# A change to a kernel

A Trainium2 kernel in Tile. Each change is traced through the code before it is run; then its result is given, and at the end why.

## The inputs

From the reference program:

~~~python
kernel_name = 'mk_seq_postln_d1_jaxref_r4_c9e7ab'
_drawn_inputs = setup_inputs
def setup_inputs(seed: int=0):
    np.random.seed(seed)
    _w = jnp.asarray
    def _L0_attn_setup():
        import jax, jax.numpy as jnp
        import numpy as np
        B, T, D_MODEL, D_STATE = (8, 512, 256, 64)
        key = jax.random.key(seed)
        ks = jax.random.split(key, 11)
        def lecun(k, shape):
            fan_in = shape[0]
            return jax.random.normal(k, shape, jnp.float32) / jnp.sqrt(jnp.float32(fan_in))
        return {'x': jax.random.normal(ks[0], (B, T, D_MODEL), jnp.float32), 'W_in': lecun(ks[1], (D_MODEL, D_STATE)), 'b_in': jnp.zeros((D_STATE,), jnp.float32), 'W_gate': lecun(ks[2], (D_MODEL, D_MODEL)), 'b_gate': jnp.zeros((D_MODEL,), jnp.float32), 'A': lecun(ks[3], (D_STATE, D_STATE)), 'Bm': lecun(ks[4], (D_STATE, D_STATE)), 'C': lecun(ks[5], (D_MODEL, D_STATE)), 'D': lecun(ks[6], (D_MODEL, D_STATE)), 'W_out': lecun(ks[7], (D_MODEL, D_MODEL)), 'b_out': jnp.zeros((D_MODEL,), jnp.float32)}
    _L0_attn_in = _L0_attn_setup()
    def _L0_ffn_setup():
        import jax, jax.numpy as jnp
        import numpy as np
        def _binarize(w):
            alpha = jax.lax.stop_gradient(jnp.mean(jnp.abs(w), axis=1, keepdims=True))
            bw = alpha * jnp.sign(w)
            return w + jax.lax.stop_gradient(bw - w)
        key = jax.random.key(seed)
        k1, k2, k3, k4, k5 = jax.random.split(key, 5)
        D, H = (256, 1024)
        x = jax.random.normal(k1, (64, 196, D), dtype=jnp.float32)
        w1 = jax.random.normal(k2, (H, D), dtype=jnp.float32) * 0.02
        b1 = jax.random.normal(k3, (H,), dtype=jnp.float32) * 0.02
        w2 = jax.random.normal(k4, (D, H), dtype=jnp.float32) * 0.02
        b2 = jax.random.normal(k5, (D,), dtype=jnp.float32) * 0.02
        return {'x': x, 'w1': w1, 'b1': b1, 'w2': w2, 'b2': b2}
    _L0_ffn_in = _L0_ffn_setup()
    _d = {'L0_attn_x': _L0_attn_in['x'], 'L0_attn_W_in': _L0_attn_in['W_in'], 'L0_attn_b_in': _L0_attn_in['b_in'], 'L0_attn_W_gate': _L0_attn_in['W_gate'], 'L0_attn_b_gate': _L0_attn_in['b_gate'], 'L0_attn_A': _L0_attn_in['A'], 'L0_attn_Bm': _L0_attn_in['Bm'], 'L0_attn_C': _L0_attn_in['C'], 'L0_attn_D': _L0_attn_in['D'], 'L0_attn_W_out': _L0_attn_in['W_out'], 'L0_attn_b_out': _L0_attn_in['b_out'], 'L0_ffn_w1': _L0_ffn_in['w1'], 'L0_ffn_b1': _L0_ffn_in['b1'], 'L0_ffn_w2': _L0_ffn_in['w2'], 'L0_ffn_b2': _L0_ffn_in['b2']}
    _x0 = _d['L0_attn_x']
    _d['L0_attn_x'] = jax.random.normal(jax.random.fold_in(jax.random.key(seed), 1), (2, 4096, 256), dtype=_x0.dtype)
    del _x0
    return _d
def setup_inputs(seed=0):
    import zlib
    import numpy as np
    out = dict(_drawn_inputs(seed))
    spreads = {'L0_attn_b_in': (0.0, 0.52), 'L0_attn_b_gate': (0.0, 0.727), 'L0_attn_b_out': (0.0, 0.1)}
    factors = {'L0_ffn_b1': 8.0, 'L0_ffn_b2': 2.923}
    for name, (base, spread) in spreads.items():
        noise = np.random.default_rng([zlib.crc32(name.encode()), seed]).standard_normal(out[name].shape)
        drawn = base * np.exp(spread * noise) if base else spread * noise
        out[name] = jnp.asarray(drawn.astype(out[name].dtype))
    for name, factor in factors.items():
        out[name] = (out[name] * factor).astype(out[name].dtype)
    return out
~~~

## The kernel

This version passes the check below.

~~~python
from contextlib import ExitStack
import concourse.bass as bass
import concourse.tile as tile
from concourse import mybir
from concourse._compat import with_exitstack
from concourse.masks import make_identity
FP = mybir.dt.float32
FR = mybir.dt.float32r
I32 = mybir.dt.int32
AF = mybir.ActivationFunctionType
ALU = mybir.AluOpType
AX = mybir.AxisListType
PSUM = bass.MemoryType.PSUM
P = 128
B, T, DM, S, H = 2, 4096, 256, 64, 1024
KD = DM // P
KH = H // P
SEG = 64
L = T // SEG
WARM = 48
N = 512
W = B * SEG
SPC = N // W
NC = L // SPC
TB = N // P
EPS = 1e-5
TOL = 2.0**-20
TGB = 9
XTB = 8
EARLY = 500
TOP, LOW = slice(0, S), slice(S, P)
@with_exitstack
def gated_recurrence_then_binary_ffn(
    ctx: ExitStack,
    tc: tile.TileContext,
    x: bass.AP,
    xT: bass.AP,
    W_in_AB: bass.AP,
    biases: bass.AP,
    W_gate: bass.AP,
    CD: bass.AP,
    W_out: bass.AP,
    b_out: bass.AP,
    w1: bass.AP,
    w1T: bass.AP,
    w2T: bass.AP,
    b2: bass.AP,
    out: bass.AP,
):
    nc = tc.nc
    cp = ctx.enter_context(tc.tile_pool(name="const", bufs=1))
    xp = ctx.enter_context(tc.tile_pool(name="xin", bufs=2))
    wk = ctx.enter_context(tc.tile_pool(name="work", bufs=2))
    sm = ctx.enter_context(tc.tile_pool(name="small", bufs=4))
    p_s = ctx.enter_context(tc.tile_pool(name="p_s", bufs=1, space=PSUM))
    p_m = ctx.enter_context(tc.tile_pool(name="p_m", bufs=1, space=PSUM))
    p_1 = ctx.enter_context(tc.tile_pool(name="p_1", bufs=3, space=PSUM))
    p_2 = ctx.enter_context(tc.tile_pool(name="p_2", bufs=1, space=PSUM))
    st = cp.tile([P, L + 1, B, SEG], FP, name="st")
    h_of, u_of = st[TOP], st[LOW]
    wab = cp.tile([P, KD * S + P], FP, name="wab")
    w_in = [wab[:, bass.ts(k, S)] for k in range(KD)]
    ab = wab[:, KD * S :]
    cd = cp.tile([P, DM], FP, name="cd")
    w_gate = cp.tile([P, KD, DM], FP, name="w_gate")
    w_out = cp.tile([P, KD, DM], FP, name="w_out")
    sg1 = cp.tile([P, KD, H], FR, name="sg1")
    sg2 = cp.tile([P, KH, DM], FR, name="sg2")
    bias_c = cp.tile([P, 1 + KD + KH], FP, name="bias_c")
    bin_c = bias_c[:, 0:1]
    b1_c = bias_c[:, 1 + KD :]
    bg_c = cp.tile([P, KD], FP, name="bg_c")
    al1 = cp.tile([P, KH], FP, name="al1")
    al2 = wk.tile([P, 2, DM], FP, tag="hlo", name="al2", bufs=3)
    bo_r = cp.tile([P, DM], FP, name="bo_r")
    b2_r = cp.tile([P, DM], FP, name="b2_r")
    al2_r = cp.tile([P, DM], FP, name="al2_r")
    ident = cp.tile([P, P], FP, name="ident")
    ones = cp.tile([P, P], FP, name="ones")
    neg_half = cp.tile([P, TB], FP, name="neg_half")
    cnt = cp.tile([P, 2], FP, name="cnt")
    flag = cp.tile([1, 1], I32, name="flag")
    flag_f = cp.tile([1, 1], FP, name="flag_f")
    x_tiles = {}
    def load_xT(c, pieces=1):
        x_tiles[c] = xp.tile([P, KD, N], FP, tag="xt", name=f"xt{c}", bufs=XTB)
        for k in range(pieces):
            cut = slice(k * KD // pieces, (k + 1) * KD // pieces)
            nc.sync.dma_start(out=x_tiles[c][:, cut, :], in_=xT[c][:, cut, :])
    FIRST = (L - WARM) // SPC
    nc.gpsimd.memset(ones, 1.0)
    nc.gpsimd.memset(ab[:, S:], 0.0)
    nc.scalar.dma_start(out=wab[:, : KD * S + S], in_=W_in_AB)
    load_xT(FIRST, KD)
    nc.scalar.dma_start(out=bias_c, in_=biases)
    nc.sync.dma_start(out=w_gate, in_=W_gate)
    nc.gpsimd.memset(h_of[:, L - WARM, :, :], 0.0)
    nc.gpsimd.memset(h_of[:, 0, :, 0:1], 0.0)
    nc.gpsimd.memset(cnt, 0.0)
    nc.gpsimd.memset(neg_half, -0.5)
    make_identity(nc, ident)
    nc.scalar.activation(flag_f, neg_half[0:1, 0:1], AF.Gelu)
    nc.vector.tensor_scalar(bg_c, bias_c[:, 1 : 1 + KD], 0.5, None, ALU.mult)
    def u_of_chunks(*chunks):
        n = N * len(chunks) // 2
        parts = [(chunks[0], 0), (chunks[1], 0) if len(chunks) == 2 else (chunks[0], 1)]
        ps = p_1.tile([P, N], FP, tag="h", name=f"ps_u{chunks[0]}")
        for k in range(KD):
            for (c, i), r in zip(parts, (LOW, TOP)):
                nc.tensor.matmul(
                    ps[r, :n],
                    w_in[k],
                    x_tiles[c][:, k, bass.ts(i, n)],
                    start=k == 0,
                    stop=k == KD - 1,
                    skip_group_check=True,
                )
        for (c, i), r in zip(parts, (LOW, TOP)):
            to = u_of[:, bass.ds(c * SPC + i * n // W, n // W)].rearrange("p j b k -> p (j b k)")
            if r is TOP and c == FIRST:
                nc.scalar.activation(to, ps[r, :n], AF.Identity, bias=bin_c[r, :])
            else:
                nc.vector.tensor_scalar(to, ps[r, :n], bin_c[r, :], None, ALU.add)
        have_u.update(chunks)
        yield
    p_h = p_s.tile([P, W], FP, name="ps_s")
    def idle_products(n):
        for _ in range(n):
            nc.tensor.matmul(p_h, ones, ones, start=True, stop=True)
    def steps(j):
        nc.tensor.matmul(p_h, ab, st[:, j].rearrange("p b k -> p (b k)"), start=True, stop=True)
        nc.scalar.activation(h_of[:, j + 1].rearrange("p b k -> p (b k)"), p_h[TOP, :], AF.Tanh)
    def first_states():
        nc.scalar.copy(h_of[:, 0, :, 1:SEG], h_of[:, L, :, 0 : SEG - 1])
    def compare():
        d = cp.tile([S, B, SEG - 1], FP, name="d")
        nc.vector.tensor_sub(d, h_of[:, L, :, 0 : SEG - 1], h_of[:, 0, :, 1:SEG])
        yield
        nc.vector.tensor_mul(d, d, d)
        yield
        nc.vector.tensor_scalar(d, d, TOL * TOL, None, ALU.is_le)
        yield
        nc.vector.tensor_reduce(cnt[TOP, 0:1], d, AX.XY, ALU.add)
        yield
    def count():
        ps = p_1.tile([P, N], FP, tag="h", name="ps_cnt")
        nc.tensor.matmul(ps[0:1, 0:1], ones[:, 0:1], cnt[:, 0:1], start=True, stop=True)
        nc.vector.tensor_copy(flag, ps[0:1, 0:1])
    def load_weights():
        nc.sync.dma_start(out=cd, in_=CD)
        nc.sync.dma_start(out=w_out, in_=W_out)
        nc.sync.dma_start(out=bo_r, in_=b_out.partition_broadcast(P))
        nc.sync.dma_start(out=b2_r, in_=b2.partition_broadcast(P))
    def halve_weights():
        nc.vector.tensor_scalar(w_out, w_out, 0.5, None, ALU.mult)
        nc.vector.tensor_scalar(bo_r, bo_r, 0.5, None, ALU.mult)
    def signs(dst, src, nm):
        for i in range(2):
            neg = wk.tile([P, N], FP, tag="xlo", name=f"neg{nm}_{i}")
            nc.vector.tensor_scalar(neg, src[:, bass.ts(i, N)], 0.0, None, ALU.is_lt)
            nc.vector.scalar_tensor_tensor(
                dst[:, bass.ts(i, N)], src[:, bass.ts(i, N)], 0.0, neg, ALU.is_gt, ALU.subtract
            )
    w_tiles = {}
    def load_w(n):
        half = bass.ts(n % 2, KH // 2)
        if n < 2:
            t = wk.tile([P, H], FP, tag="h", name=f"w1t{n}")
            nc.sync.dma_start(out=t, in_=w1T[:, n, :])
            t2 = wk.tile([P, KH // 2, DM], FP, tag="xhi", name=f"w1n{n}")
            nc.sync.dma_start(out=t2, in_=w1[:, half, :])
            w_tiles[n] = t, t2
        else:
            t = wk.tile([P, KH // 2, DM], FP, tag="h", name=f"w2t{n}")
            nc.sync.dma_start(out=t, in_=w2T[:, half, :])
            w_tiles[n] = t, None
    def prepare_w(n):
        half = bass.ts(n % 2, KH // 2)
        t, t2 = w_tiles[n]
        if n < 2:
            nc.vector.tensor_reduce(al1[:, half], t2, AX.X, ALU.add, apply_absolute_value=True)
            nc.vector.tensor_scalar(al1[:, half], al1[:, half], 1.0 / DM, None, ALU.mult)
            signs(sg1[:, n, :], t, f"a{n}")
        else:
            nc.vector.tensor_reduce(
                al2[:, n % 2, :],
                t.rearrange("p j d -> p d j"),
                AX.X,
                ALU.add,
                apply_absolute_value=True,
            )
            if n == 3:
                nc.vector.tensor_add(al2[:, 0, :], al2[:, 0, :], al2[:, 1, :])
            signs(
                sg2[:, half, :].rearrange("p j d -> p (j d)"),
                t.rearrange("p j d -> p (j d)"),
                f"b{n}",
            )
    def mean_w2():
        ps = p_1.tile([P, N], FP, tag="h", name="ps_al2")
        nc.tensor.matmul(ps[:, :DM], ones, al2[:, 0, :], start=True, stop=True)
        nc.vector.tensor_scalar(al2_r, ps[:, :DM], 1.0 / H, None, ALU.mult)
        yield
    class Stats:
        def __init__(self, r, name):
            self.r, self.name = r, name
            self.bs = sm.tile([P, TB, 6], FP, tag="bs", name=f"bs_{name}")
            self.mv = sm.tile([P, TB, 2], FP, tag="mv", name=f"mv_{name}")
            self.rs = sm.tile([P, TB], FP, tag="rs", name=f"rs_{name}")
        def gather(self, blocks):
            for i in blocks:
                nc.vector.bn_stats(self.bs[:, i, :], self.r[:, i, :])
        def merge(self, blocks):
            for i in blocks:
                nc.vector.bn_aggr(self.mv[:, i, :], self.bs[:, i, :])
        def root(self, blocks):
            cut = slice(blocks[0], blocks[-1] + 1)
            rs = self.rs[:, cut]
            nc.vector.tensor_scalar(rs, self.mv[:, cut, 1], EPS, None, ALU.add)
            nc.gpsimd.tensor_tensor(rs, rs, neg_half[:, cut], ALU.pow)
        def shift(self, blocks):
            cut = slice(blocks[0], blocks[-1] + 1)
            self.sh = sm.tile([P, TB], FP, tag="nm", name=f"nm_{self.name}_{blocks[0]}")
            nc.vector.scalar_tensor_tensor(
                self.sh[:, cut], self.mv[:, cut, 0], -1.0, self.rs[:, cut], ALU.mult, ALU.mult
            )
        def apply(self, blocks, engine):
            for i in blocks:
                r, rs = self.r[:, i, :], self.rs[:, i : i + 1]
                if engine is nc.scalar:
                    nc.scalar.activation(r, r, AF.Identity, bias=self.sh[:, i : i + 1], scale=rs)
                else:
                    nc.vector.tensor_scalar(r, r, self.mv[:, i, 0:1], rs, ALU.subtract, ALU.mult)
    def all_stats(r, name):
        st = Stats(r, name)
        for what in (st.gather, st.merge, st.root):
            what(range(TB))
        return st
    waiting = None
    def later(what, *args):
        if waiting is None:
            what(*args)
        else:
            waiting.append((what, args))
            if len(waiting) > 1:
                what, args = waiting.pop(0)
                what(*args)
    def gates(chunks, size, x_of=lambda c: x_tiles[c.c]):
        room = size
        for c in chunks:
            xt_ = x_of(c)
            c.t = wk.tile([P, KD, N], FP, tag="tg", name=f"tg{c.nm}", bufs=TGB)
            for m in range(KD):
                ps = p_1.tile([P, N], FP, tag="h", name=f"ps_g{c.nm}_{m}")
                for k in range(KD):
                    i = 0
                    while i < TB:
                        n = min(room, TB - i)
                        cut = bass.ds(i * P, n * P)
                        nc.tensor.matmul(
                            ps[:, cut],
                            w_gate[:, k, bass.ts(m, P)],
                            xt_[:, k, cut],
                            start=k == 0 and i == 0,
                            stop=k == KD - 1,
                            skip_group_check=True,
                        )
                        i += n
                        room -= n
                        if k == KD - 1 and i == TB:
                            later(c.tanh, m, ps)
                        if room == 0:
                            room = size
                            yield
    class Chunk:
        def __init__(self, c, name, at=lambda a, c: a[c]):
            self.c, self.nm, self.at, self.xt = c, name, at, None
            self.far = False
        def load_x(self):
            self.xt = xp.tile([P, KD, N], FP, tag="xt", name=f"xt_{self.nm}", bufs=XTB)
            nc.sync.dma_start(out=self.xt, in_=self.at(xT, self.c))
        def load_gate_x(self):
            load_xT(self.c)
        def load(self):
            c, nm = self.c, self.nm
            self.hu = xp.tile([P, N], FP, tag="hu", name=f"hu{nm}", bufs=3)
            for r, src in (
                (TOP, h_of[:, bass.ds(c * SPC + 1, SPC)]),
                (LOW, u_of[:, bass.ds(c * SPC, SPC)]),
            ):
                nc.sync.dma_start(out=self.hu[r, :], in_=src.rearrange("p j b k -> p (j b k)"))
        def load_n(self):
            c, nm = self.c, self.nm
            self.xn = xp.tile([P, TB, DM], FP, tag="xn", name=f"xn{nm}", bufs=4)
            nc.sync.dma_start(out=self.xn, in_=self.at(x, c))
        def add_row(self, r, row):
            for i in range(TB):
                nc.gpsimd.tensor_tensor(r[:, i, :], r[:, i, :], row, ALU.add)
        def gate(self):
            yield from gates([self], TB, lambda c: c.xt)
        def tanh(self, m, ps):
            nc.scalar.activation(
                self.t[:, m, :], ps, AF.Tanh, bias=bg_c[:, m : m + 1], scale=0.5
            )
        def mix(self):
            nm, xt_ = self.nm, self.xt
            ps = p_m.tile([P, KD, N], FP, tag="m", name=f"ps_y{nm}")
            for m in range(KD):
                nc.tensor.matmul(
                    ps[:, m, :], cd[:, bass.ts(m, P)], self.hu, start=True, stop=True
                )
                if m < KD - 1:
                    yield
            self.add_row(self.xn, bo_r)
            self.d = wk.tile([P, KD, N], FP, tag="o", name=f"d{nm}", bufs=1)
            nc.vector.tensor_sub(self.d, ps, xt_)
            yield
        def mix_end(self):
            d = self.d
            nc.vector.scalar_tensor_tensor(d, self.t, 1.0, d, ALU.add, ALU.mult)
            yield
            y = self.y = self.t
            nc.vector.scalar_tensor_tensor(y, self.xt, 2.0, d, ALU.mult, ALU.add)
            yield
        def project(self, half, pool=p_m, tag="m"):
            nm = self.nm
            if half == 0:
                self.ps_z = pool.tile([P, TB, DM], FP, tag=tag, name=f"ps_z{nm}")
            last = (half + 1) * TB // 2 - 1
            for i in range(half * TB // 2, last + 1):
                for k in range(KD):
                    nc.tensor.matmul(
                        self.ps_z[:, i, :],
                        self.y[:, k, bass.ts(i, P)],
                        w_out[:, k, :],
                        start=k == 0,
                        stop=k == KD - 1,
                    )
                if i < last:
                    yield
            if half == 1:
                x1 = self.x1 = self.xn
                nc.vector.scalar_tensor_tensor(x1, self.xn, 2.0, self.ps_z, ALU.mult, ALU.add)
                self.st1 = all_stats(x1, f"a{nm}")
            yield
        def shift(self):
            self.st1.shift(range(TB))
            yield
        def norm(self, engine=nc.scalar):
            self.st1.apply(range(TB), engine)
            yield
        def turn(self, apart=False):
            nm = self.nm
            ps = p_m.tile([P, KD, N], FP, tag="m", name=f"ps_t{nm}")
            for k in range(KD):
                for i in range(TB):
                    nc.tensor.transpose(
                        ps[:, k, bass.ts(i, P)], self.x1[:, i, bass.ts(k, P)], ident
                    )
            self.hi = wk.tile([P, KD, N], FR, tag="xhi", name=f"xhi{nm}")
            self.lo = wk.tile([P, KD, N], FR, tag="xlo", name=f"xlo{nm}")
            cuts = [slice(k, k + 1) for k in range(KD)] if apart else [slice(0, KD)]
            for k in cuts:
                nc.scalar.copy(self.hi[:, k, :], ps[:, k, :])
            for k in cuts:
                nc.vector.tensor_sub(self.lo[:, k, :], ps[:, k, :], self.hi[:, k, :].bitcast(FP))
            self.h = {}
            yield
        def blocks(self):
            nm, Q = self.nm, P // 32
            xb = wk.tile([P, DM // 32, TB, 32], FP, tag="xb", name=f"xb{nm}", bufs=1)
            nc.vector.transpose(
                out=xb, in_=self.x1.rearrange("p i (b r) -> p b i r", r=32)
            )
            self.lo = wk.tile([P, KD, N], FR, tag="xlo", name=f"xlo{nm}")
            for a in range(Q):
                for q in range(Q):
                    nc.sync.dma_start(
                        out=self.lo.bitcast(FP)[bass.ts(q, 32), :, bass.ts(a, P)],
                        in_=xb[bass.ts(a, 32), q :: Q, :, :].rearrange("p k i c -> p k (i c)"),
                    )
            yield
        def split(self):
            self.hi = wk.tile([P, KD, N], FR, tag="xhi", name=f"xhi{self.nm}")
            nc.scalar.copy(self.hi, self.lo.bitcast(FP))
            nc.vector.tensor_sub(self.lo, self.lo.bitcast(FP), self.hi.bitcast(FP))
            self.h = {}
            self.far = True
        def rest(self):
            self.add_row(self.x1, b2_r)
            yield
        def up(self, g, apart=False, between=None):
            nm = f"{self.nm}_{g}"
            h = wk.tile([P, 2, N], FP, tag="h", name=f"h{nm}")
            hi = wk.tile([P, 2, N], FR, tag="hhi", name=f"hhi{nm}", bufs=3)
            self.h[g] = h, hi
            for i in range(2):
                j = 2 * g + i
                ps = p_1.tile([P, N], FP, tag="h", name=f"ps_h{nm}_{i}")
                for n, (k, part) in enumerate((k, p) for p in (self.hi, self.lo) for k in range(KD)):
                    nc.tensor.matmul(
                        ps,
                        sg1[:, k, bass.ts(j, P)],
                        part[:, k, :],
                        start=n == 0,
                        stop=n == 2 * KD - 1,
                    )
                to = h[:, i, :]
                if self.far:
                    to = to.rearrange("p (i a c) -> p a i c", a=P // 32, c=32)
                nc.scalar.activation(
                    to,
                    ps.rearrange("p (a i c) -> p a i c", a=P // 32, c=32) if self.far else ps,
                    AF.Gelu,
                    bias=b1_c[:, j : j + 1],
                    scale=al1[:, j : j + 1],
                )
                if i == 0 and between is not None:
                    between()
                if i == 1:
                    for part in range(2) if apart else [slice(0, 2)]:
                        nc.scalar.copy(hi[:, part, :], h[:, part, :])
                yield
        def low(self, g, apart=False):
            h, hi = self.h[g]
            lo = wk.tile([P, 2, N], FR, tag="hlo", name=f"hlo{self.nm}_{g}", bufs=3)
            for i in range(2) if apart else [slice(0, 2)]:
                nc.vector.tensor_sub(lo[:, i, :], h[:, i, :], hi[:, i, :].bitcast(FP))
            self.h[g] = hi, lo
            yield
        def down_tiles(self, apart=False):
            nm = self.nm
            self.ps_o = p_2.tile([P, TB, DM], FP, tag="o", name=f"ps_o{nm}")
            self.banks = [(self.ps_o, tb, tb % 2 == 0) for tb in range(TB)]
            if apart:
                other = p_m.tile([P, TB, DM], FP, tag="m", name=f"ps_p{nm}")
                self.banks = [((self.ps_o, other)[tb % 2], tb // 2 * 2, True) for tb in range(TB)]
        def down_part(self, j, tb):
            ps, i, first = self.banks[tb]
            for part in self.h[j // 2]:
                nc.tensor.matmul(
                    ps[:, i, :],
                    part[:, j % 2, bass.ts(tb, P)],
                    sg2[:, j, :],
                    start=j == 0 and part is self.h[j // 2][0] and first,
                    stop=j == KH - 1 and part is self.h[j // 2][1],
                    skip_group_check=True,
                )
        def scale(self, blocks=range(TB)):
            cut = slice(blocks[0], blocks[-1] + 1)
            if blocks[0] == 0:
                self.o = wk.tile([P, TB, DM], FP, tag="o", name=f"o{self.nm}", bufs=1)
            ps, i, _ = self.banks[blocks[0]]
            row = al2_r.unsqueeze(1).to_broadcast([P, len(blocks), DM])
            nc.vector.tensor_tensor(
                self.o[:, cut, :], ps[:, i : i + len(blocks), :], row, ALU.mult
            )
        def add(self, blocks=range(TB), engine=nc.vector):
            cut = slice(blocks[0], blocks[-1] + 1)
            engine.tensor_tensor(
                self.x1[:, cut, :], self.x1[:, cut, :], self.o[:, cut, :], ALU.add
            )
            yield
        def stats(self):
            self.st2 = all_stats(self.x1, f"b{self.nm}")
            yield
        def store(self, blocks=range(TB), engine=nc.vector, queue=nc.sync):
            cut = slice(blocks[0], blocks[-1] + 1)
            if engine is nc.scalar:
                self.st2.shift(blocks)
            self.st2.apply(blocks, engine)
            queue.dma_start(
                out=self.at(out, self.c)[:, cut, :], in_=self.x1[:, cut, :]
            )
            yield
        def down(self, g, apart=False):
            if g == 0:
                self.down_tiles(apart)
            for i in range(2):
                for tb in range(TB):
                    self.down_part(2 * g + i, tb)
                if i == 0:
                    yield
            if g == KH // 2 - 1:
                self.scale()
            yield
        def down_end(self):
            st2 = self.st2 = Stats(self.x1, f"b{self.nm}")
            def products(tb):
                for j in range(KH // 2, KH):
                    self.down_part(j, tb)
                self.scale(range(tb, tb + 1))
            def add(tb):
                for _ in self.add(range(tb, tb + 1), nc.gpsimd if tb < TB - 1 else nc.vector):
                    pass
            def store(tb, engine):
                cut = slice(tb, tb + 1)
                st2.apply([tb], engine)
                queue = nc.scalar if tb % 2 else nc.sync
                queue.dma_start(out=self.at(out, self.c)[:, cut, :], in_=self.x1[:, cut, :])
            for tb in range(2):
                products(tb)
                add(tb)
            st2.gather([0])
            products(2)
            add(2)
            st2.gather([1])
            st2.merge([0, 1])
            st2.root([0, 1])
            products(3)
            add(3)
            st2.shift([0, 1])
            store(0, nc.scalar)
            store(1, nc.scalar)
            st2.gather([2, 3])
            st2.merge([2, 3])
            st2.root([2, 3])
            store(2, nc.vector)
            store(3, nc.vector)
            yield
        def redo(self):
            self.load_x()
            self.load()
            self.load_n()
            pieces = [self.gate, self.mix, self.mix_end, lambda: self.project(0), lambda: self.project(1)]
            pieces += [self.shift, self.norm, self.turn, self.rest]
            for g in range(KH // 2):
                pieces += [lambda g=g, f=f: f(g) for f in (self.up, self.low, self.down)]
            for piece in pieces + [self.add, self.stats, self.store]:
                for _ in piece():
                    pass
    ch = [Chunk(c, f"{c}") for c in range(NC)]
    COST = {"u": 2000, "gate": 860, "part": 640, "mix": 860, "project": 860, "turn": 860, "up": 860, "down": 860}
    plan = [*range(L - WARM, L), *range(L)]
    done = 0
    since = 0
    have_u = set()
    def ready():
        return done < len(plan) and plan[done] // SPC in have_u
    def next_steps():
        nonlocal done
        steps(plan[done])
        done += 1
        if done == WARM:
            first_states()
        for i in range(3):
            if done == WARM + (i + 1) * SPC:
                ch[i].load()
        for what, args in waiting or ():
            what(*args)
        if waiting:
            waiting.clear()
    def emit(what, pieces, pace=5600):
        nonlocal since
        for _ in pieces:
            since += COST.get(what, 0)
            if since >= pace:
                since = min(since - pace, pace // 2)
                if ready():
                    next_steps()
    def step():
        if ready():
            next_steps()
    def do(i, what, *args, pace=5600):
        if not 0 <= i < len(ch):
            return
        if what == "load":
            need = WARM + (ch[i].c + 1) * SPC
            while done < need:
                next_steps()
            ch[i].load()
        elif what in ("load_n", "load_x", "load_gate_x"):
            getattr(ch[i], what)()
        else:
            emit(what, getattr(ch[i], what)(*args), pace)
    early = gates([ch[i] for i in (4, 5, 6, 7, 0, 1, 2, 3, 8, 9)], 3)
    def parts(n, pace):
        emit("part", (next(early, None) for _ in range(n)), pace)
    ET = mybir.EngineType
    with tc.manual_schedule(engines={ET.PE, ET.Activation, ET.DVE, ET.Pool, ET.SP}):
        waiting = []
        for c in range(FIRST + 1, FIRST + 6):
            load_xT(c)
        idle_products(7)
        emit("u", u_of_chunks(FIRST), 1 << 30)
        since = 0
        pairs = [(5, 6), (7, 8), (9, 10), (11, 12), (13, 14), (), (1, 2)]
        loads = [[10, 11], [12, 13], [14, 15, 0], [1, 2], [3], [], []]
        for n, pair in enumerate(pairs):
            before = 2 if n == 0 else 1
            parts(before, EARLY)
            if pair:
                emit("", u_of_chunks(*pair))
                if pair == (13, 14):
                    emit("", u_of_chunks(15, 0))
                emit("u", [None], EARLY)
            for c in loads[n]:
                load_xT(c)
            if n == 0:
                load_weights()
            if n == 3:
                halve_weights()
            if n >= 5:
                load_xT(n + 3)
                for i in ((0,), (1, 2))[n - 5]:
                    ch[i].load_n()
            for i in range(7 - before):
                if 1 <= n < 5 and i == 0:
                    load_w(n - 1)
                if 2 <= n < 6 and i == 3:
                    prepare_w(n - 2)
                parts(1 if (n, i) != (6, 5) else 0, EARLY)
        assert done >= WARM + SPC, done
        emit("u", u_of_chunks(3), EARLY)
        for i in range(4):
            ch[i].xt = x_tiles[i]
        do(0, "mix", pace=850)
        do(0, "mix_end")
        parts(1, 600)
        assert done >= WARM + 2 * SPC, done
        do(1, "mix", pace=850)
        do(1, "mix_end")
        parts(1, 600)
        do(0, "project", 0, p_2, "o", pace=1700)
        do(0, "project", 1, pace=1700)
        assert done >= WARM + 3 * SPC, done
        do(2, "mix", pace=1700)
        do(0, "shift")
        do(1, "project", 0, p_2, "o", pace=1700)
        do(0, "norm")
        do(1, "project", 1, pace=1700)
        mixed = ch[2].mix_end()
        next(mixed)
        parts(2, 1700)
        while waiting:
            next_steps()
        waiting = None
        do(0, "turn", True)
        emit("", mean_w2())
        do(1, "norm", nc.vector)
        do(0, "rest")
        next(mixed)
        parts(2, 1700)
        for i in (4, 5):
            do(i, "load_x")
        end = len(ch) - 1
        parts_met = compare()
        since = -1 << 40
        late = gates(ch[10:], TB)
        for c in range(end):
            far = 0 < c < end - 1
            if c > 0:
                do(c + 1, "shift")
                do(c + 1, "norm")
                do(c - 1, "low", 3)
                if far:
                    do(c + 1, "blocks")
            do(c, "up", 0)
            step()
            do(c - 1, "down", 2)
            if c > 0:
                do(c + 2, "mix")
                do(c + 2, "mix_end")
            do(c, "low", 0)
            do(c + 3, "load")
            do(c + 6, "load_x")
            if c % 2 == 0:
                do(10 + c // 2, "load_gate_x")
            do(c, "up", 1)
            step()
            do(c - 1, "down", 3)
            def add():
                do(c - 1, "add", range(TB), nc.gpsimd if c == end - 1 else nc.vector)
                if c < end - 1:
                    do(c - 1, "stats")
            if 1 <= c <= 12:
                add()
                emit("gate", (next(late, None) for _ in range(KD)))
            if not far:
                do(c + 1, "turn")
            do(c, "low", 1)
            if not 1 <= c <= 12:
                add()
            do(c + 1, "rest")
            do(c, "up", 2)
            if c < end - 1:
                do(c - 1, "store", range(TB), nc.scalar)
                do(c + 3, "load_n")
            do(c, "low", 2)
            if c == end - 1:
                do(c - 1, "stats")
            if c == end - 2:
                assert done == len(plan), done
                next(parts_met)
                next(parts_met)
            step()
            do(c, "down", 0)
            do(c + 2, "project", 0)
            do(c + 2, "project", 1)
            do(c, "up", 3, False, ch[c + 1].split if far else None)
            step()
            do(c, "down", 1)
            if c == end - 1:
                do(c - 1, "store")
            if c == end - 2:
                next(parts_met)
                next(parts_met)
        count()
        do(end, "up", 0)
        do(end - 1, "low", 3)
        do(end, "low", 0)
        do(end - 1, "down", 2)
        do(end - 1, "down", 3)
        do(end, "up", 1)
        do(end - 1, "add")
        do(end - 1, "stats")
        do(end, "low", 1)
        do(end, "up", 2)
        do(end, "low", 2)
        do(end, "down", 0, True)
        do(end, "up", 3, True)
        do(end - 1, "store", range(TB), nc.scalar)
        do(end, "low", 3, True)
        do(end, "down", 1)
        do(end, "down_end")
    hs = cp.tile([P, L + 1 + 7, B], FP, name="hs")
    met = nc.values_load(flag, min_val=0, max_val=B * S * (SEG - 1))
    with tc.If(met < B * S * (SEG - 1)):
        nc.vector.memset(hs[TOP, L, :], 0.0)
        with tc.For_i(0, SEG, 1) as k:
            nc.vector.tensor_copy(hs[TOP, 0, :], hs[TOP, L, :])
            nc.vector.tensor_copy(hs[LOW, 0:L, :].unsqueeze(3), u_of[:, 0:L, :, bass.ds(k, 1)])
            for j in range(L):
                nc.tensor.matmul(p_h[:, 0:B], ab, hs[:, j, :], start=True, stop=True)
                nc.scalar.activation(hs[TOP, j + 1, :], p_h[TOP, 0:B], AF.Tanh)
            nc.vector.tensor_copy(
                h_of[:, 1 : L + 1, :, bass.ds(k, 1)], hs[TOP, 1 : L + 1, :].unsqueeze(3)
            )
        with tc.For_i(0, NC, 1) as c:
            Chunk(c, "s", lambda a, c: a[bass.ds(c, 1)].squeeze(0)).redo()
def kernel(**inputs):
    import numpy as np
    import concourse.bacc as bacc
    from concourse.bass_utils import run_bass_kernel_spmd
    v = {k.removeprefix("L0_"): np.asarray(a) for k, a in inputs.items()}
    rows = lambda a, n: np.ascontiguousarray(a.reshape(n, P, -1).transpose(1, 0, 2))
    xs = v["attn_x"].reshape(B, SEG, L, DM).transpose(2, 0, 1, 3)
    arrays = {
        "x": xs.reshape(NC, TB, P, DM).transpose(0, 2, 1, 3),
        "xT": xs.reshape(NC, N, KD, P).transpose(0, 3, 2, 1),
        "W_in_AB": np.concatenate(
            [*v["attn_W_in"].reshape(KD, P, S), np.concatenate([v["attn_A"], v["attn_Bm"]], 0)], 1
        ),
        "biases": np.concatenate(
            [
                np.concatenate([v["attn_b_in"]] * 2).reshape(P, 1),
                v["attn_b_gate"].reshape(KD, P).T,
                v["ffn_b1"].reshape(KH, P).T,
            ],
            1,
        ),
        "W_gate": rows(v["attn_W_gate"], KD),
        "CD": np.concatenate([v["attn_C"].T, v["attn_D"].T], 0),
        "W_out": rows(v["attn_W_out"], KD),
        "b_out": v["attn_b_out"],
        "w1": rows(v["ffn_w1"], KH),
        "w1T": rows(v["ffn_w1"].T, KD),
        "w2T": rows(v["ffn_w2"].T, KH),
        "b2": v["ffn_b2"],
    }
    arrays = {f"in_{k}": np.ascontiguousarray(a) for k, a in arrays.items()}
    nc = bacc.Bacc("TRN2", target_bir_lowering=False, num_devices=1)
    args = [
        nc.dram_tensor(k, a.shape, mybir.dt.from_np(a.dtype), kind="ExternalInput").ap()
        for k, a in arrays.items()
    ]
    args.append(nc.dram_tensor("out_y", (NC, P, TB, DM), FP, kind="ExternalOutput").ap())
    with tile.TileContext(nc) as tc:
        gated_recurrence_then_binary_ffn(tc, *args)
    r = run_bass_kernel_spmd(nc, [arrays], core_ids=[0])
    y = r.results[0]["out_y"].transpose(0, 2, 1, 3).reshape(L, B, SEG, DM)
    return np.ascontiguousarray(y.transpose(1, 2, 0, 3).reshape(B, T, DM))
~~~

## The check

Each version is built for the chip and then run in the instruction-level simulator with its race detector on. The run must end, and the outputs must be finite and agree with the reference within bounds. A version can fail by a data race, a semaphore race, a deadlock, NaN or inf, wrong values, a read of memory that it has not written, or a refusal by the build. The simulator fills memory that was never written with NaN and refuses most reads of bytes that still belong to an earlier tile. Tile gives a tile its slot at its first write; tiles of one tag take their slots in the order in which the code first writes them, while other ready work may be reordered; a deadlock over slots is found when the kernel is built. The race detector takes semaphore waits and drains, with what follows from them, as order. Queue order serves between TensorE's matmuls and transposes, except in the row-tile case below; on another engine it does not order a compute instruction's write after an earlier compute instruction's read, whatever the distance. It also counts as data races, when nothing orders them, two engines on one PSUM bank and 32-partition quadrant, reads included; two matmuls from different row tiles of one tiling mode into one bank and quadrant; and two Pool instructions in which different Q7 cores both read or both write the same 16 partitions, the cores being counted from each operand's start partition. A wait on an engine's compute instruction covers its earlier compute instructions. Most reads of SBUF or PSUM bytes last written under another tensor's name are refused, padding included.

## Change 1, to the kernel above

~~~diff
--- before.py
+++ after.py
@@ -281,14 +281,13 @@
             nc.sync.dma_start(out=self.xt, in_=self.at(xT, self.c))
         def load_gate_x(self):
             load_xT(self.c)
-        def load(self):
-            c, nm = self.c, self.nm
-            self.hu = xp.tile([P, N], FP, tag="hu", name=f"hu{nm}", bufs=3)
-            for r, src in (
-                (TOP, h_of[:, bass.ds(c * SPC + 1, SPC)]),
-                (LOW, u_of[:, bass.ds(c * SPC, SPC)]),
-            ):
-                nc.sync.dma_start(out=self.hu[r, :], in_=src.rearrange("p j b k -> p (j b k)"))
+        def load_u(self):
+            self.hu = xp.tile([P, N], FP, tag="hu", name=f"hu{self.nm}", bufs=3)
+            src = u_of[:, bass.ds(self.c * SPC, SPC)]
+            nc.sync.dma_start(out=self.hu[LOW, :], in_=src.rearrange("p j b k -> p (j b k)"))
+        def load_h(self):
+            src = h_of[:, bass.ds(self.c * SPC + 1, SPC)]
+            nc.sync.dma_start(out=self.hu[TOP, :], in_=src.rearrange("p j b k -> p (j b k)"))
         def load_n(self):
             c, nm = self.c, self.nm
             self.xn = xp.tile([P, TB, DM], FP, tag="xn", name=f"xn{nm}", bufs=4)
@@ -341,7 +340,9 @@
             if half == 1:
                 x1 = self.x1 = self.xn
                 nc.vector.scalar_tensor_tensor(x1, self.xn, 2.0, self.ps_z, ALU.mult, ALU.add)
-                self.st1 = all_stats(x1, f"a{nm}")
+            yield
+        def stats1(self):
+            self.st1 = all_stats(self.x1, f"a{self.nm}")
             yield
         def shift(self):
             self.st1.shift(range(TB))
@@ -380,16 +381,19 @@
                         in_=xb[bass.ts(a, 32), q :: Q, :, :].rearrange("p k i c -> p k (i c)"),
                     )
             yield
-        def split(self):
+        def split_hi(self):
             self.hi = wk.tile([P, KD, N], FR, tag="xhi", name=f"xhi{self.nm}")
             nc.scalar.copy(self.hi, self.lo.bitcast(FP))
+            yield
+        def split_lo(self):
             nc.vector.tensor_sub(self.lo, self.lo.bitcast(FP), self.hi.bitcast(FP))
             self.h = {}
             self.far = True
+            yield
         def rest(self):
             self.add_row(self.x1, b2_r)
             yield
-        def up(self, g, apart=False, between=None):
+        def up(self, g, apart=False):
             nm = f"{self.nm}_{g}"
             h = wk.tile([P, 2, N], FP, tag="h", name=f"h{nm}")
             hi = wk.tile([P, 2, N], FR, tag="hhi", name=f"hhi{nm}", bufs=3)
@@ -415,8 +419,6 @@
                     bias=b1_c[:, j : j + 1],
                     scale=al1[:, j : j + 1],
                 )
-                if i == 0 and between is not None:
-                    between()
                 if i == 1:
                     for part in range(2) if apart else [slice(0, 2)]:
                         nc.scalar.copy(hi[:, part, :], h[:, part, :])
@@ -520,9 +522,11 @@
             yield
         def redo(self):
             self.load_x()
-            self.load()
+            self.load_u()
+            self.load_h()
             self.load_n()
             pieces = [self.gate, self.mix, self.mix_end, lambda: self.project(0), lambda: self.project(1)]
+            pieces += [self.stats1]
             pieces += [self.shift, self.norm, self.turn, self.rest]
             for g in range(KH // 2):
                 pieces += [lambda g=g, f=f: f(g) for f in (self.up, self.low, self.down)]
@@ -545,7 +549,7 @@
             first_states()
         for i in range(3):
             if done == WARM + (i + 1) * SPC:
-                ch[i].load()
+                ch[i].load_h()
         for what, args in waiting or ():
             what(*args)
         if waiting:
@@ -568,7 +572,8 @@
             need = WARM + (ch[i].c + 1) * SPC
             while done < need:
                 next_steps()
-            ch[i].load()
+            ch[i].load_u()
+            ch[i].load_h()
         elif what in ("load_n", "load_x", "load_gate_x"):
             getattr(ch[i], what)()
         else:
@@ -604,6 +609,7 @@
                 load_xT(n + 3)
                 for i in ((0,), (1, 2))[n - 5]:
                     ch[i].load_n()
+                    ch[i].load_u()
             for i in range(7 - before):
                 if 1 <= n < 5 and i == 0:
                     load_w(n - 1)
@@ -616,22 +622,24 @@
             ch[i].xt = x_tiles[i]
         do(0, "mix", pace=850)
         do(0, "mix_end")
-        parts(1, 600)
+        parts(2, 600)
         assert done >= WARM + 2 * SPC, done
         do(1, "mix", pace=850)
         do(1, "mix_end")
         parts(1, 600)
         do(0, "project", 0, p_2, "o", pace=1700)
         do(0, "project", 1, pace=1700)
+        do(0, "stats1")
         assert done >= WARM + 3 * SPC, done
         do(2, "mix", pace=1700)
         do(0, "shift")
         do(1, "project", 0, p_2, "o", pace=1700)
         do(0, "norm")
         do(1, "project", 1, pace=1700)
+        do(1, "stats1")
         mixed = ch[2].mix_end()
         next(mixed)
-        parts(2, 1700)
+        parts(1, 1700)
         while waiting:
             next_steps()
         waiting = None
@@ -660,8 +668,13 @@
             do(c - 1, "down", 2)
             if c > 0:
                 do(c + 2, "mix")
-                do(c + 2, "mix_end")
+                mixed = ch[c + 2].mix_end() if c + 2 <= end else iter(())
+                for _ in range(1 if c == end - 2 else 2):
+                    next(mixed, None)
             do(c, "low", 0)
+            if c == end - 1:
+                next(parts_met)
+                next(parts_met)
             do(c + 3, "load")
             do(c + 6, "load_x")
             if c % 2 == 0:
@@ -669,6 +682,8 @@
             do(c, "up", 1)
             step()
             do(c - 1, "down", 3)
+            if c > 0:
+                next(mixed, None)
             def add():
                 do(c - 1, "add", range(TB), nc.gpsimd if c == end - 1 else nc.vector)
                 if c < end - 1:
@@ -679,32 +694,35 @@
             if not far:
                 do(c + 1, "turn")
             do(c, "low", 1)
+            if c == end - 1:
+                next(parts_met)
+                next(parts_met)
             if not 1 <= c <= 12:
                 add()
             do(c + 1, "rest")
             do(c, "up", 2)
+            if far:
+                do(c + 1, "split_hi")
+            do(c, "low", 2)
             if c < end - 1:
                 do(c - 1, "store", range(TB), nc.scalar)
                 do(c + 3, "load_n")
-            do(c, "low", 2)
             if c == end - 1:
                 do(c - 1, "stats")
             if c == end - 2:
                 assert done == len(plan), done
-                next(parts_met)
-                next(parts_met)
             step()
             do(c, "down", 0)
             do(c + 2, "project", 0)
             do(c + 2, "project", 1)
-            do(c, "up", 3, False, ch[c + 1].split if far else None)
+            if far:
+                do(c + 1, "split_lo")
+            do(c + 2, "stats1")
+            do(c, "up", 3)
             step()
             do(c, "down", 1)
             if c == end - 1:
                 do(c - 1, "store")
-            if c == end - 2:
-                next(parts_met)
-                next(parts_met)
         count()
         do(end, "up", 0)
         do(end - 1, "low", 3)
~~~

### Trace

1. Hunks in order.
   - `load` splits into `load_u` (tag `hu`, LOW rows, allocates) and `load_h` (TOP rows).
   - `project` loses `all_stats`, which becomes `stats1` (tags `bs`, `mv`, `rs`).
   - `split` becomes `split_hi` (ACT, tag `xhi`) and `split_lo` (DVE, in place on `xlo`). `up` loses `between`.
   - `redo` follows suit. `next_steps` calls `load_h`, and `do("load")` calls both halves.
   - `load_u` for chunks 0, 1, 2 goes beside `load_n` at n = 5, 6.
   - The early `parts` go from 1, 1, 2, 2 to 2, 1, 1, 2.
   - In the main loop, `mix_end` is driven by hand and one piece moves at c = end - 2.
   - `compare` pieces move to c = end - 1. `store`/`low`, the split pieces and `stats1` are reordered.

2. Does `self.hu` exist before `load_h`? SPC = 4, NC = 16 and FIRST = 4. With pace 500 each part (640) and each "u" (2000) gives one step when ready. `done` after n = 0..5 is 8, 16, 24, 32, 40, 47. In n = 6 the first part gives 48 and the "u" gives 49, then `load_u` of 1 and 2 is written, then five parts give 54. `done == 52` comes after `load_u(0)` at n = 5, and 56 and 60 come later still. The attribute exists each time.

3. Are the u rows written before `load_u`? Chunk 0 comes from `u_of_chunks(15, 0)` at n = 4, and chunks 1 and 2 from the pair emitted at n = 6 above the loads. Three `hu` slots hold three tiles. Both halves are filled before `mix`: `load_h(0)` at 52, `load_h(1)` at 56, `load_h(2)` at 60. Closed.

4. Does the moved part break the `tg` ring of nine? One chunk is 16 units at three per part. The 48 parts of the loop cover 144 units, which are chunks 4, 5, 6, 7, 0, 1, 2, 3, 8: nine tiles, all slots taken. Chunk 9's `tanh(0)` falls in its 8th unit, inside part 51. That part now stands before `do(0, "project", 0, ...)`, so ACT waits for chunk 0's `t` (its `y`), last read by the projection on PE.
   - Can PE get there? Mixes at pace 850 take `done` from 55 to 57, two parts give 59, the second mix 61, and part 51 gives 62. The step tanh is written first, and the flush then writes `tanh(9, 0)`.
   - PE next holds project blocks 0 and 1, then a step product that needs only the state already written, then blocks 2 and 3. None needs an ACT instruction behind `tanh(9, 0)`, and `y` comes from earlier DVE work.
   - ACT stalls and then goes on. No cycle.

5. Do the parts still add up? 48 + 2 + 1 + 1 + 2 = 54, and 160 units need 54 calls. Chunk 9 is completed.

6. Split pieces. At c = 1..13, `split_hi` reads `lo` after the `blocks` DMAs, which were written near the top of the same trip. The `xhi` ring has two slots; chunk c - 1's tile was last read in `up(c-1, 3)` one trip earlier, and chunk c holds the other. `split_lo` follows with the same tile, and sets `h` and `far` before the next trip's `up(0)`. Both are generators, driven by `emit`. Chunks 1 and 15 still use `turn`. Closed.

7. `stats1`. After `project(1)` it is called for chunks 0 and 1, for c + 2 in the loop, and in `redo` before `shift`. Each `shift` finds `st1`. The order of `st1` and `st2` tiles is unchanged.

8. `compare`. It has four yields. It is advanced twice after `low(0)` and twice after `low(1)` at c = 14, so `cnt` is written before `count()`. Its inputs are complete, since `done == len(plan)` is asserted at c = 13.

9. `mix_end` by hand. Its first piece is `scalar_tensor_tensor(d, self.t, 1.0, d, ...)`; its second is `scalar_tensor_tensor(y, self.xt, 2.0, d, ...)`, the last reader of `d`.
   - c = 1 and c = 7: `range(2)` runs both pieces, and the later `next(mixed, None)` merely ends the generator.
   - c = 14: c + 2 = 16 exceeds end = 15, so the iterator is empty.
   - c = 13 = end - 2: `range(1)` runs only the first piece for chunk 15. The second comes at `if c > 0: next(mixed, None)`, after `do(c - 1, "down", 3)`.

10. What does DVE receive between those pieces at c = 13? `low(0)`, then `down(12, 3)`. There g == KH // 2 - 1 = 3, so `self.scale()` runs. It does `self.o = wk.tile([P, TB, DM], FP, tag="o", ..., bufs=1)` and writes it with `nc.vector.tensor_tensor`. Chunk 15's `d` is `wk.tile([P, KD, N], FP, tag="o", ..., bufs=1)`: same pool, same tag, one slot.

11. Is the slot free at that write? `d15` was first written by the subtraction in `mix(15)`, in the same trip, before `down(12, 3)`. It is released only when all its accessors are done, and the y piece is one of them. The y piece is written behind `scale(12)`.
   - Could DVE take the y piece first? The block is `tc.manual_schedule(engines={ET.PE, ET.Activation, ET.DVE, ...})`, which names DVE, so its instructions keep the written order. Step 4's stall was across ACT and PE; here waiter and releaser are both on DVE.
   - Could `o12` have taken the slot before `d15`? No: the first write of `d15` comes earlier on the same engine.
   - Did the earlier code have this? It ran both pieces before `down`, so `d` was dead when `scale` needed the slot. The split of chunk 2 before the loop has no `scale` between its halves.
   So `scale(12)` waits for the slot of `d15`, and the reader that frees it stands behind `scale(12)`.

12. Weighing. The loads, split pieces, statistics, part counts and compare pieces close. The single `o` slot at c = 13 gives a cycle that depends on no timing, and a slot cycle is found while the kernel is built, before any value is computed. The forecast is a deadlock over tag `o`. What remains uncertain is only whether the manual order of DVE is strict.

Verdict before the run: it deadlocks (chance of passing: 4 in 100).

### Result

The version deadlocked.

~~~text
DeadlockException: Deadlock detected!
Tile o12_3813 (needed by I-3814, InstTensorTensor from kernel.py::457) is waiting for a slot of tag 'o' of pool 'work' (bufs=1); all of that tag's slots are held by d15_3777.
Tile ps_o13_3862 (needed by I-3863, InstMatmult from kernel.py::443) is waiting for a slot of tag 'o' of pool 'p_2' (bufs=1); all of that tag's slots are held by ps_o12_3640.
If the tiles on a line above must be live at the same time, raise bufs= for their tag or give some of them another tag.
  line 796, in kernel: with tile.TileContext(nc) as tc:
~~~

## Trying a fix

Steps 10 and 11 found it. The message's first line is their cycle: `o12_3813`, needed by I-3814, lacks the one `o` slot of pool `work`, held by `d15_3777`. The `p_2` line follows: `ps_o13_3862` waits for `ps_o12_3640`, which the stuck `scale` of chunk 12 reads.

~~~diff
--- before.py
+++ after.py
@@ -682,7 +682,7 @@
             do(c, "up", 1)
             step()
-            do(c - 1, "down", 3)
             if c > 0:
                 next(mixed, None)
+            do(c - 1, "down", 3)
             def add():
                 do(c - 1, "add", range(TB), nc.gpsimd if c == end - 1 else nc.vector)
~~~

At c = 13 the last reader of `d15` now precedes `scale` of chunk 12 on DVE, yet stays behind `low(0)` and `up(1)` as the change intended. Its inputs are ready: the 24 late gate calls ended at c = 12. No tile or byte is added, and other trips merely end a generator. The remaining risk is a second fault in trips 13 to 15 or a race among the moved pieces; the walk of rings `xhi`, `xlo`, `xn`, `hu` shows none. Chance of passing: 90 in 100.

The patched version passed the check.

The pass confirms that the second piece of `mix_end` for chunk 15 may stand before `down(12, 3)`, and that no second fault in the rest of the change stops the check; the patched version was not run on a chip. The patch cures the fault. It gives up only the delay of that piece past `scale(12)`. By the code, `range(2)` in every trip would also mend it, but would lose the whole delay.

## Why change 1 failed

The deciding rule is slot allocation at first write and release after every accessor. The check states the first part; the message, in which the tile from `mix` still holds the slot, bears out the second. The written order on DVE comes from `tc.manual_schedule(engines=...)`. The earlier kernel was protected by running both pieces of `mix_end` before `down`.

On a chip. The build stops while the instructions are being ordered, so no program exists and nothing reaches a chip.

The trace in hindsight. Steps 9 to 11 decided it, and they hold: one piece at c = 13, one `o` slot, and the reader behind `scale(12)` on DVE. The result agrees with strict DVE order, the doubt of step 12: the reader did not overtake the blocked write. The trace did not mention the follow-on wait over the `o` slot of `p_2`.

To carry over. When a change moves a tile's last reader later, list every first write to that tile's tag between the reader's old and new places, and compare `bufs` with the tiles still live there plus the new one, on the special trip above all. If no slot is free, the wait is harmless only where some slot's release does not itself depend on the waiting write. On a manually ordered engine, a reader written behind that write on the same engine does depend on it.
